# A change to a kernel

A Trainium2 kernel in raw Bass. Each change is traced through the code before it is run; then its result is given, and at the end why.

## The inputs

From the reference program:

~~~python
kernel_name = 'mk_dlrm_tower_d1_rec_r8_a0dd41'
~~~

The reference program's inputs, by name, type and shape:

~~~text
r_dense_t: float32 [2048, 256]
ids: int32 [2048, 26]
tbl_0: float32 [1000, 64]
tbl_1: float32 [1000, 64]
tbl_2: float32 [1250, 64]
tbl_3: float32 [1000, 64]
tbl_4: float32 [1250, 64]
tbl_5: float32 [125000, 64]
tbl_6: float32 [1250, 64]
tbl_7: float32 [1000, 64]
tbl_8: float32 [12500, 64]
tbl_9: float32 [1250, 64]
tbl_10: float32 [1000, 64]
tbl_11: float32 [1250, 64]
tbl_12: float32 [125000, 64]
tbl_13: float32 [1000, 64]
tbl_14: float32 [1000, 64]
tbl_15: float32 [1250, 64]
tbl_16: float32 [12500, 64]
tbl_17: float32 [125000, 64]
tbl_18: float32 [1000, 64]
tbl_19: float32 [12500, 64]
tbl_20: float32 [1250, 64]
tbl_21: float32 [1000, 64]
tbl_22: float32 [1000, 64]
tbl_23: float32 [1250, 64]
tbl_24: float32 [1000, 64]
tbl_25: float32 [1250, 64]
W_top1: float32 [768, 512]
b_top1: float32 [512]
W_top2: float32 [512, 256]
b_top2: float32 [256]
W_top3: float32 [256, 1]
L0_rec_Wd: float32 [128, 256]
L0_rec_gd: float32 [128]
L0_rec_bd: float32 [128]
L0_rec_Ws: float32 [128, 64]
L0_rec_gs: float32 [128]
L0_rec_bs: float32 [128]
L0_rec_Wsi: float32 [32, 26]
L0_rec_gsi: float32 [32]
L0_rec_bsi: float32 [32]
L0_rec_Wl: float32 [512, 528]
L0_rec_gl: float32 [512]
L0_rec_bl: float32 [512]
~~~

## The kernel

This version passes the check below.

~~~python
from contextlib import ExitStack
import concourse.bass as bass
from concourse import mybir
F32 = mybir.dt.float32
I32 = mybir.dt.int32
F32R = mybir.dt.float32r
ALU = mybir.AluOpType
ACT = mybir.ActivationFunctionType
AX_X = mybir.AxisListType.X
P = 128
BATCH = 2048
N_TABLES = 26
D_SPARSE = 64
D_DENSE = 256
E = 128
PROJ = 32
MAXD = 512
DIMS_IN_USE = 384
TOP1 = 512
TOP2 = 256
EPS = 1e-5
TILES = BATCH // P
QUAD = 4
GROUPS = P // QUAD
CHUNKS = 8
GPC = GROUPS // CHUNKS
SLOTS = GPC * QUAD
ROWS = QUAD * N_TABLES
MIX_K = ROWS + 1
BLOCKS = P * N_TABLES // P // 2
ZCOLS = PROJ + 2
EXTRA = 66
CONST_ROW = 64
ZK = DIMS_IN_USE // P
DK = D_DENSE // P
BATCHES = [(0, 4), (4, 7), (7, 10), (10, 13)]
LAST_PAIR = TILES // 2 - 1
PAIR_Q = 8
PAIR_CHUNKS = 5
PAIR_PARTS = [(0, 16, 0, 0, 0), (16, 16, 0, 1, 0), (8, 16, 8, 2, 0), (24, 8, 8, 3, 0), (24, 8, 24, 3, 64),
              (16, 16, 16, 4, 0)]
ZQ = PAIR_CHUNKS + 1
PAIR_PARTS.append((0, PROJ, PROJ, PAIR_CHUNKS, 0))
ZS_PARTS = [(0, 3), (3, ZQ)]
LAST_ON_POOL = [(j, cc) for j in range(QUAD) for cc in range(ZQ) if j == 3 or (j == 2 and cc >= 3)]
ZS_DMAS = [QUAD * sum(lo <= cc < hi for _, _, _, cc, _ in PAIR_PARTS) for lo, hi in ZS_PARTS]
LAST_POOL_DMAS = [sum(lo <= cc < hi and (j, cc) in LAST_ON_POOL for _, _, _, cc, _ in PAIR_PARTS for j in range(QUAD))
                  for lo, hi in ZS_PARTS]
WL_STEPS = {0: (0, 1), 1: (2, 3), 2: (4, 5)}
TOP1_PAIRS = [(mo, kc) for mo in range(TOP1 // P) for kc in range(ZK + DK)]
TOP1_STEPS = {5: TOP1_PAIRS[:7], 6: TOP1_PAIRS[7:14], 7: TOP1_PAIRS[14:]}
def at_least(count):
    return max(count, 0) if isinstance(count, int) else count
def columns():
    at, where = 0, {}
    for name, n in (("gp", PAIR_CHUNKS), ("bp", PAIR_CHUNKS), ("gq", PAIR_CHUNKS), ("bq", PAIR_CHUNKS), ("share", PAIR_CHUNKS), ("gd", 1), ("bd", 1), ("gl", ZK), ("bl", ZK),
                    ("b1", TOP1 // P), ("b2", TOP2 // P), ("w3", TOP2 // P), ("gx", 1), ("bx", 1), ("one", 1)):
        where[name] = (at, at + n)
        at += n
    return where, at
def dlrm_tower(nc, rows, ids, row_offsets, dense, ws, mix, bs_row, gs_rows, wd, wl_pairs, wl_x, pick_p, pick_q, ident,
               cols, w1, w2, y):
    where, n_cols = columns()
    with ExitStack() as ctx:
        def sb(name, shape, dt=F32):
            return ctx.enter_context(nc.sbuf_tensor(name, shape, dt))
        def bank(name):
            return ctx.enter_context(nc.psum_tensor(name, [P, 512], F32))
        def sem(name):
            return ctx.enter_context(nc.semaphore(name))
        col = sb("col_sb", [P, n_cols])
        ident_sb = sb("ident_sb", [P, P])
        pick_p_sb = sb("pick_p_sb", [P, PAIR_CHUNKS, PROJ])
        pick_q_sb = sb("pick_q_sb", [P, PAIR_CHUNKS, PROJ])
        offs = sb("offs_sb", [P, N_TABLES])
        ws_sb = sb("ws_sb", [P, 2, E])
        ws_hi = sb("ws_hi", [P, 2, E], F32R)
        ws_lo = sb("ws_lo", [P, 2, E], F32R)
        ws_mean = sb("ws_mean", [P, 2])
        mix_sb = sb("mix_sb", [MIX_K, QUAD, PROJ])
        mix_mean = sb("mix_mean", [ROWS, QUAD])
        mix_sum = sb("mix_sum", [1, P])
        gs_sb = sb("gs_sb", [ROWS, E])
        wd_sb = sb("wd_sb", [P, DK, E])
        wl_raw = sb("wl_raw", [P, PAIR_CHUNKS, MAXD])
        wl_hi = sb("wl_hi", [P, ZQ, MAXD], F32R)
        wl_lo = sb("wl_lo", [P, ZQ, MAXD], F32R)
        wlx_raw = sb("wlx_raw", [PROJ, MAXD])
        wl_extra = sb("wl_extra", [EXTRA, MAXD])
        gain_p = sb("gain_p", [P, PAIR_CHUNKS])
        offset_p = sb("offset_p", [P, PAIR_CHUNKS])
        pair_gain = sb("pair_gain", [P, PAIR_CHUNKS])
        sum_p = sb("sum_p", [P, PAIR_CHUNKS])
        sum_q = sb("sum_q", [P, PAIR_CHUNKS])
        sum_pq = sb("sum_pq", [P, PAIR_CHUNKS])
        fold_z = sb("fold_z", [P, PAIR_CHUNKS, EXTRA])
        fold_x = sb("fold_x", [PROJ, EXTRA])
        w1_sb = sb("w1_sb", [P, ZK + DK, TOP1])
        w2_sb = sb("w2_sb", [P, TOP1 // P, TOP2])
        ones = sb("ones_sb", [P, 1])
        zero_one = sb("zero_one", [P, 2])
        eps = sb("eps_sb", [P, 1])
        ids_raw = sb("ids_raw", [P, 2, N_TABLES], I32)
        idx = sb("idx_sb", [P, 2, N_TABLES], I32)
        emb = [sb(f"emb{b}", [P, BLOCKS, 2, D_SPARSE]) for b in range(2)]
        gate = sb("gate", [1, 2])
        table_row = sb("table_row", [P, 1])
        gate_dve = sb("gate_dve", [1, 1])
        emb_hi = sb("emb_hi", [P, BLOCKS * P], F32R)
        emb_lo = sb("emb_lo", [P, BLOCKS * P], F32R)
        y0sq = sb("y0sq", [ROWS, 2, GPC, E])
        ss = sb("ss_sb", [ROWS, 2, GPC])
        sd0 = sb("sd0_sb", [ROWS, 2, GPC])
        r0 = sb("r0_sb", [ROWS, 2, GPC])
        y0s = [sb(f"y0s{b}", [MIX_K, GPC, E]) for b in range(2)]
        y1sq = sb("y1sq", [P, SLOTS, PROJ])
        v1 = sb("v1_sb", [P, SLOTS])
        sd1 = sb("sd1_sb", [P, SLOTS])
        r1 = sb("r1_sb", [P, SLOTS])
        nbuf = [sb(f"nbuf{b}", [P, SLOTS, ZCOLS]) for b in range(2)]
        zt = [sb(f"zt{b}", [P, ZCOLS, GROUPS]) for b in range(2)]
        zs = [sb(f"zs{b}", [P, ZQ, P]) for b in range(2)]
        dense_x = [sb(f"dense_x{b}", [P, DK, P]) for b in range(2)]
        x_stats = sb("x_stats", [P, 6])
        x_mv = sb("x_mv", [P, 2])
        x_sd = sb("x_sd", [P, 1])
        x_r = sb("x_r", [P, 1])
        xn = sb("xn_sb", [P, E])
        x_sums = sb("x_sums", [EXTRA, P])
        x_t = [sb(f"x_t{b}", [P, P]) for b in range(2)]
        o_stats = sb("o_stats", [P, 6])
        o_mv = sb("o_mv", [P, 2])
        o_sd = sb("o_sd", [P, 1])
        o_r = sb("o_r", [P, 1])
        zn = sb("zn_sb", [P, DIMS_IN_USE])
        zs_hi = sb("zs_hi", [P, ZQ, P], F32R)
        zs_lo = sb("zs_lo", [P, ZQ, P], F32R)
        top_in = sb("top_in", [P, ZK + DK, P])
        h1 = sb("h1_sb", [P, TOP1 // P, P])
        h2 = sb("h2_sb", [P, TOP2 // P, P])
        y_rows = sb("y_rows", [1, TILES, P])
        p_emb = bank("p_emb")
        p_y0 = [bank(f"p_y0_{b}") for b in range(2)]
        p_y1 = [bank(f"p_y1_{b}") for b in range(2)]
        p_z = bank("p_z")
        p_out = bank("p_out")
        p_x = p_out[:, 0:P]
        p_mlp = bank("p_mlp")
        def c(name, i=0, p0=0, p1=P):
            return col[p0:p1, where[name][0] + i:where[name][0] + i + 1]
        offs_in = sem("offs_in")
        weights_in = sem("weights_in")
        picks_in = sem("picks_in")
        late_weights_in = sem("late_weights_in")
        top_weights_in = sem("top_weights_in")
        mix_sum_in = sem("mix_sum_in")
        ids_in = [sem(f"ids_in{b}") for b in range(2)]
        idx_ready = sem("idx_ready")
        gate_passed = sem("gate_passed")
        rows_in = [[sem(f"rows_in{b}_{i}") for i in range(BLOCKS)] for b in range(2)]
        emb_tp = sem("emb_tp")
        emb_hi_ready = sem("emb_hi_ready")
        emb_lo_ready = sem("emb_lo_ready")
        ws_hi_ready = sem("ws_hi_ready")
        ws_lo_ready = sem("ws_lo_ready")
        y0_ready = sem("y0_ready")
        ss_ready = sem("ss_ready")
        sd0_ready = sem("sd0_ready")
        r0_ready = sem("r0_ready")
        y0s_ready = sem("y0s_ready")
        y1_ready = sem("y1_ready")
        sq_ready = sem("sq_ready")
        v1_ready = sem("v1_ready")
        sd1_ready = sem("sd1_ready")
        r1_ready = sem("r1_ready")
        n_ready = sem("n_ready")
        z_ready = sem("z_ready")
        zt_ready = sem("zt_ready")
        zs_in = [[sem(f"zs_in{b}_{part}") for part in range(2)] for b in range(2)]
        last_z_in = [sem(f"last_z_in{part}") for part in range(2)]
        dense_x_in = [sem(f"dense_x_in{b}") for b in range(2)]
        dense_m_in = sem("dense_m_in")
        x_mm = sem("x_mm")
        x_sd_ready = sem("x_sd_ready")
        x_step = sem("x_step")
        xn_ready = sem("xn_ready")
        xt_tp = sem("xt_tp")
        x_ready = sem("x_ready")
        sx_mm = sem("sx_mm")
        sx_ready = sem("sx_ready")
        sums_placed = sem("sums_placed")
        out_mm = sem("out_mm")
        o_step = sem("o_step")
        o_sd_ready = sem("o_sd_ready")
        zn_ready = sem("zn_ready")
        z_tp = sem("z_tp")
        z_t_ready = sem("z_t_ready")
        top1_mm = sem("top1_mm")
        zs_hi_ready = sem("zs_hi_ready")
        zs_lo_ready = sem("zs_lo_ready")
        h1_ready = sem("h1_ready")
        top2_mm = sem("top2_mm")
        h2_ready = sem("h2_ready")
        top3_mm = sem("top3_mm")
        y_ready = sem("y_ready")
        y_out = sem("y_out")
        gate_set = sem("gate_set")
        constants_set = sem("constants_set")
        mean_step = sem("mean_step")
        centred = sem("centred")
        mix_sum_mm = sem("mix_sum_mm")
        mix_sum_ready = sem("mix_sum_ready")
        fold_step = sem("fold_step")
        fold_ready = sem("fold_ready")
        fold_mm = sem("fold_mm")
        wl_scaled = sem("wl_scaled")
        wl_extra_ready = sem("wl_extra_ready")
        wl_hi_ready = sem("wl_hi_ready")
        wl_lo_ready = sem("wl_lo_ready")
        SMALL_LOADS, LATE_LOADS, TOP_LOADS = 8, 2, 2
        block = ctx.enter_context(nc.Block())
        def tile_no(it, b):
            return it * 2 + b
        def exists(t):
            return 0 <= t < TILES if isinstance(t, int) else True
        def is_chunk(s):
            return 0 <= s < TILES * CHUNKS if isinstance(s, int) else True
        def finishes(t):
            return exists(t) and not (isinstance(t, int) and t == TILES - 2)
        def walk(engine, pair):
            pair(0)
            pair(1)
            with engine.Fori(2, LAST_PAIR) as it:
                pair(it)
            pair(LAST_PAIR)
            pair(LAST_PAIR + 1)
            pair(LAST_PAIR + 2)
        @block.sync
        def _(sp):
            sp.dma_start(ids_raw[:, 0, :], ids[0]).then_inc(ids_in[0], 16)
            sp.dma_start(offs[:], row_offsets).then_inc(offs_in, 16)
            sp.dma_start(ws_sb[:], ws).then_inc(weights_in, 16)
            sp.dma_start(ident_sb[:], ident).then_inc(weights_in, 16)
            sp.dma_start(ids_raw[:, 1, :], ids[1]).then_inc(ids_in[1], 16)
            sp.dma_start(mix_sb[0:ROWS], mix).then_inc(weights_in, 16)
            sp.dma_start(wd_sb[:], wd).then_inc(weights_in, 16)
            sp.dma_start(dense_x[0][:], dense[0]).then_inc(dense_x_in[0], 16)
            sp.dma_start(col[:], cols).then_inc(weights_in, 16)
            sp.dma_start(gs_sb[:], gs_rows).then_inc(weights_in, 16)
            for b in range(2):
                sp.dma_start(y0s[b][ROWS:MIX_K], bs_row).then_inc(weights_in, 16)
            sp.dma_start(pick_p_sb[:], pick_p).then_inc(picks_in, 16)
            sp.dma_start(pick_q_sb[:], pick_q).then_inc(picks_in, 16)
            sp.dma_start(wlx_raw[:], wl_x).then_inc(late_weights_in, 16)
            sp.dma_start(wl_raw[:], wl_pairs).then_inc(late_weights_in, 16)
            sp.dma_start(w1_sb[:], w1).then_inc(top_weights_in, 16)
            sp.dma_start(w2_sb[:], w2).then_inc(top_weights_in, 16)
            sp.wait_ge(mix_sum_ready, 1)
            sp.dma_start(mix_sb[ROWS:MIX_K], mix_sum[:].rearrange("o (j p) -> o j p", j=QUAD)).then_inc(mix_sum_in, 16)
            def tile(it, b):
                t = tile_no(it, b)
                if exists(t - 2):
                    sp.wait_ge(top1_mm, at_least(t - 2))
                    sp.dma_start(top_in[:, ZK:ZK + DK, :], dense[t - 2]).then_inc(dense_m_in, 16)
                if exists(t + 1):
                    sp.wait_ge(x_mm, at_least(t))
                    sp.dma_start(dense_x[1 - b][:], dense[t + 1]).then_inc(dense_x_in[1 - b], 16)
                if exists(t + 2):
                    sp.wait_ge(idx_ready, at_least(t + 1))
                    sp.dma_start(ids_raw[:, b, :], ids[t + 2]).then_inc(ids_in[b], 16)
                if exists(t - 1):
                    sp.wait_ge(zt_ready, at_least(t * CHUNKS))
                    for p0, n_p, q0, cc, row in PAIR_PARTS:
                        n_q = PAIR_Q if cc < PAIR_CHUNKS else 2
                        part = 0 if cc < ZS_PARTS[0][1] else 1
                        for j in range(QUAD):
                            if not exists(t) and (j, cc) in LAST_ON_POOL:
                                continue
                            sp.dma_start(zs[1 - b][row:row + n_p * n_q, cc, 32 * j:32 * j + 32],
                                         zt[1 - b][32 * j + p0:32 * j + p0 + n_p, q0:q0 + n_q, :]
                                         ).then_inc(zs_in[1 - b][part], 16)
            def pair(it):
                for b in range(2):
                    tile(it, b)
            walk(sp, pair)
            sp.wait_ge(y_ready, TILES)
            sp.dma_start(y, y_rows[:]).then_inc(y_out, 16)
            sp.wait_ge(y_out, 16)
        @block.gpsimd
        def _(pool):
            def tile(it, b):
                t = tile_no(it, b)
                if not exists(t):
                    return
                pool.wait_ge(gate_set, 1)
                pool.wait_ge(idx_ready, at_least(t + 1))
                pool.wait_ge(gate_passed, at_least(t))
                nc.gpsimd.tensor_tensor(gate[:, 1:2], gate[:, 0:1], gate[:, 0:1], ALU.add).then_inc(gate_passed, 1)
                for i in range(BLOCKS):
                    for h in range(2):
                        blk = h * BLOCKS + i
                        nc.gpsimd.indirect_dma_start(
                            emb[b][:, i, h, :], None, rows,
                            bass.IndirectOffsetOnAxis(ap=idx[:, b, blk:blk + 1], axis=0),
                        ).then_inc(rows_in[b][i], 16)
            def pair(it):
                for b in range(2):
                    tile(it, b)
            walk(pool, pair)
            pool.wait_ge(zt_ready, TILES * CHUNKS)
            b = (TILES - 1) % 2
            for p0, n_p, q0, cc, row in PAIR_PARTS:
                n_q = PAIR_Q if cc < PAIR_CHUNKS else 2
                part = 0 if cc < ZS_PARTS[0][1] else 1
                for j in range(QUAD):
                    if (j, cc) in LAST_ON_POOL:
                        pool.dma_start(zs[b][row:row + n_p * n_q, cc, 32 * j:32 * j + 32],
                                       zt[b][32 * j + p0:32 * j + p0 + n_p, q0:q0 + n_q, :]
                                       ).then_inc(last_z_in[part], 16)
        @block.tensor
        def _(pe):
            def embed_transposes(t, b, q):
                lo, hi = BATCHES[q]
                pe.wait_ge(emb_lo_ready, at_least(t * 4 + q))
                for i in range(lo, hi):
                    pe.wait_ge(rows_in[b][i], at_least((t - b) * 16 + 32))
                    last = nc.tensor.transpose(p_emb[:, (i - lo) * P:(i - lo + 1) * P],
                                               emb[b][:, i, :, :].rearrange("p h d -> p (h d)"), ident_sb[:])
                last.then_inc(emb_tp, 1)
            def x_matmul(t, b):
                pe.wait_ge(dense_x_in[b], at_least((t - b) * 8 + 16))
                if not isinstance(t, int) or t >= 3:
                    pe.wait_ge(zn_ready, t - 2)
                elif t == 2:
                    pe.wait_ge(wl_extra_ready, 1)
                for kc in range(DK):
                    last = nc.tensor.matmul(p_x, dense_x[b][:, kc, :], wd_sb[:, kc, :],
                                            start=kc == 0, stop=kc == DK - 1)
                last.then_inc(x_mm, 1)
            def fold_matmul(k):
                if k == 0:
                    pe.wait_ge(late_weights_in, 16 * LATE_LOADS)
                    pe.wait_ge(fold_ready, 1)
                    pe.wait_ge(sx_ready, 2)
                for cc in range(2 * k, min(2 * k + 2, PAIR_CHUNKS)):
                    nc.tensor.matmul(p_out[0:EXTRA, :], fold_z[:, cc, :], wl_raw[:, cc, :], start=cc == 0, stop=False)
                if k == 2:
                    nc.tensor.matmul(p_out[0:EXTRA, :], fold_x[:], wlx_raw[:], start=False, stop=True
                                     ).then_inc(fold_mm, 1)
            def wl_matmul(t, k):
                if k == 0:
                    sums = min(t + 3, TILES) if isinstance(t, int) else t + 3
                    pe.wait_ge(sx_ready, sums)
                    pe.wait_ge(zs_lo_ready, at_least(2 * t + 1))
                    pe.wait_ge(zn_ready, at_least(t))
                    pe.wait_ge(wl_lo_ready, 1)
                if k == 1:
                    pe.wait_ge(zs_lo_ready, at_least(2 * t + 2))
                for cc in WL_STEPS[k]:
                    n = P if cc < PAIR_CHUNKS else EXTRA
                    for z, w in ((zs_hi, wl_hi), (zs_hi, wl_lo), (zs_lo, wl_hi)):
                        last = nc.tensor.matmul(p_out[:], z[0:n, cc, :], w[0:n, cc, :],
                                                start=cc == 0 and z is zs_hi and w is wl_hi,
                                                stop=cc == ZQ - 1 and z is zs_lo)
                if k == 2:
                    last.then_inc(out_mm, 1)
            def x_transpose(t):
                pe.wait_ge(xn_ready, t + 1)
                nc.tensor.transpose(p_x, xn[:], ident_sb[:]).then_inc(xt_tp, 1)
            def x_sum(t, b):
                pe.wait_ge(x_ready, t + 1)
                nc.tensor.matmul(p_out[CONST_ROW:CONST_ROW + 2, 0:P], zero_one[:], x_t[b][:],
                                 start=True, stop=True, tile_position=(0, CONST_ROW)).then_inc(sx_mm, 1)
            pe.wait_ge(centred, 2)
            nc.tensor.matmul(p_mlp[0:1, 0:P], ones[0:ROWS, :], mix_sb[0:ROWS].rearrange("r j p -> r (j p)"),
                             start=True, stop=True).then_inc(mix_sum_mm, 1)
            pe.wait_ge(weights_in, 16 * SMALL_LOADS)
            x_matmul(0, 0)
            x_transpose(0)
            x_sum(0, 0)
            embed_transposes(0, 0, 0)
            pe.wait_ge(mix_sum_in, 16)
            pe.wait_ge(ws_lo_ready, 1)
            def top2_matmul(t):
                pe.wait_ge(h1_ready, at_least(t + 1))
                for mo in range(TOP2 // P):
                    for kc in range(TOP1 // P):
                        last = nc.tensor.matmul(p_mlp[:, mo * P:(mo + 1) * P], w2_sb[:, kc, mo * P:(mo + 1) * P],
                                                h1[:, kc, :], start=kc == 0, stop=kc == TOP1 // P - 1)
                last.then_inc(top2_mm, 1)
            def top3_matmul(t):
                pe.wait_ge(h2_ready, at_least(t + 1))
                for kc in range(TOP2 // P):
                    last = nc.tensor.matmul(p_mlp[0:1, 0:P], c("w3", kc), h2[:, kc, :],
                                            start=kc == 0, stop=kc == TOP2 // P - 1)
                last.then_inc(top3_mm, 1)
            def z_matmul(s, k):
                m = (k - 3) % 2
                pe.wait_ge(n_ready, at_least(s + 1))
                pe.wait_ge(zt_ready, at_least(s))
                for g in range(GPC):
                    for j in range(QUAD):
                        slot = QUAD * g + j
                        last = nc.tensor.matmul(p_z[32 * j:32 * j + 32, g * ZCOLS:(g + 1) * ZCOLS],
                                                nbuf[m][:, slot, 0:PROJ], nbuf[m][:, slot, :],
                                                start=True, stop=True, tile_position=(0, 32 * j))
                last.then_inc(z_ready, 1)
            def step(it, b, k):
                t = tile_no(it, b)
                s = t * CHUNKS + k
                if k % 2 == 1 and k < 7 and exists(t):
                    embed_transposes(t, b, (k + 1) // 2)
                if k == 7 and exists(t + 1):
                    embed_transposes(t + 1, 1 - b, 0)
                if k == 5 and exists(t - 2):
                    pe.wait_ge(zn_ready, at_least(t - 1))
                    pe.wait_ge(y_ready, at_least(t - 2))
                    for kc in range(ZK):
                        last = nc.tensor.transpose(p_mlp[:, kc * P:(kc + 1) * P], zn[:, kc * P:(kc + 1) * P],
                                                   ident_sb[:])
                    last.then_inc(z_tp, 1)
                if is_chunk(s - 2):
                    m = k % 2
                    pe.wait_ge(y0s_ready, at_least(s - 1))
                    pe.wait_ge(n_ready, at_least(s - 3))
                    for g in range(GPC):
                        last = nc.tensor.matmul(p_y1[m][:, g * P:(g + 1) * P], y0s[m][:, g, :],
                                                mix_sb[:].rearrange("r j p -> r (j p)"), start=True, stop=True)
                    last.then_inc(y1_ready, 1)
                if is_chunk(s):
                    pe.wait_ge(emb_lo_ready, at_least(t * 4 + k // 2 + 1))
                    pe.wait_ge(y0s_ready, at_least(s - 1))
                    for g2 in range(2):
                        g = 2 * k + g2
                        for x, w in ((emb_hi, ws_hi), (emb_hi, ws_lo), (emb_lo, ws_hi)):
                            last = nc.tensor.matmul(p_y0[k % 2][0:ROWS, g2 * 256:(g2 + 1) * 256],
                                                    x[:, ROWS * g:ROWS * (g + 1)],
                                                    w[:].rearrange("p h e -> p (h e)"),
                                                    start=x is emb_hi and w is ws_hi, stop=x is emb_lo)
                    last.then_inc(y0_ready, 1)
                if k == 7 and exists(t + 1):
                    x_sum(t + 1, 1 - b)
                if is_chunk(s - 3) and not exists(t):
                    z_matmul(s - 3, k)
                if k < 3 and exists(t - 2):
                    wl_matmul(t - 2, k)
                if k == 3 and finishes(t - 3):
                    top2_matmul(t - 3)
                if k == 4 and finishes(t - 3):
                    top3_matmul(t - 3)
                if k >= 5 and exists(t - 2):
                    if k == 5:
                        pe.wait_ge(z_t_ready, at_least(t - 1))
                        pe.wait_ge(dense_m_in, at_least((t - 1) * 16))
                        pe.wait_ge(top_weights_in, 16 * TOP_LOADS)
                    for mo, kc in TOP1_STEPS[k]:
                        last = nc.tensor.matmul(p_mlp[:, mo * P:(mo + 1) * P], w1_sb[:, kc, mo * P:(mo + 1) * P],
                                                top_in[:, kc, :], start=kc == 0, stop=kc == ZK + DK - 1)
                    if k == 7:
                        last.then_inc(top1_mm, 1)
                if k == 6 and exists(t + 1):
                    x_transpose(t + 1)
                if k == 7 and isinstance(t, int) and t == TILES:
                    top2_matmul(TILES - 2)
                    top3_matmul(TILES - 2)
                if k < 3 and isinstance(t, int) and t == 1:
                    fold_matmul(k)
                if is_chunk(s - 3) and exists(t):
                    z_matmul(s - 3, k)
                if k == 4 and exists(t + 1):
                    x_matmul(t + 1, 1 - b)
            def pair(it):
                for b in range(2):
                    for k in range(CHUNKS):
                        step(it, b, k)
            walk(pe, pair)
        @block.scalar
        def _(act):
            def embed_copy(t, q):
                lo, hi = BATCHES[q]
                act.wait_ge(emb_tp, at_least(t * 4 + q + 1))
                act.wait_ge(y0_ready, at_least((t - 1) * CHUNKS + 2 * q + 3))
                nc.scalar.copy(emb_hi[:, lo * P:hi * P], p_emb[:, 0:(hi - lo) * P]).then_inc(emb_hi_ready, 1)
            def x_root(t):
                act.wait_ge(x_step, at_least(t * 3 + 2))
                nc.scalar.activation(x_sd[:], x_mv[:, 1:2], ACT.Sqrt, bias=eps[:]).then_inc(x_sd_ready, 1)
            def x_copy(t, b):
                act.wait_ge(xt_tp, at_least(t + 1))
                act.wait_ge(n_ready, at_least((t - 1) * CHUNKS))
                act.wait_ge(sx_mm, at_least(t - 1))
                nc.scalar.activation(x_t[b][:], p_x, ACT.Identity, scale=c("gd"),
                                     bias=c("bd")).then_inc(x_ready, 1)
            def x_sum_copy(t):
                act.wait_ge(sx_mm, t + 1)
                act.wait_ge(sums_placed, at_least(t))
                nc.scalar.activation(x_sums[CONST_ROW:EXTRA, :], p_out[CONST_ROW:EXTRA, 0:P], ACT.Identity,
                                     bias=c("one", 0, CONST_ROW, EXTRA)).then_inc(sx_ready, 1)
            def x_sum_place(t, b):
                act.wait_ge(sx_ready, t + 1)
                act.wait_ge(zs_lo_ready, at_least(2 * (t - 1)))
                nc.scalar.copy(zs[b][CONST_ROW:EXTRA, ZQ - 1, :], x_sums[CONST_ROW:EXTRA, :]).then_inc(sums_placed, 1)
            act.wait_ge(constants_set, 1)
            nc.scalar.activation(table_row[:], eps[:], ACT.Sqrt)
            act.wait_ge(weights_in, 16 * SMALL_LOADS)
            act.wait_ge(centred, 1)
            nc.scalar.copy(ws_hi[:], ws_sb[:]).then_inc(ws_hi_ready, 1)
            x_root(0)
            x_copy(0, 0)
            x_sum_copy(0)
            embed_copy(0, 0)
            def prepare_weights(k):
                if k == 3:
                    act.wait_ge(fold_mm, 1)
                    nc.scalar.copy(wl_extra[:], p_out[0:EXTRA, :]).then_inc(wl_extra_ready, 1)
                if k == 4:
                    act.wait_ge(wl_scaled, 1)
                    act.wait_ge(wl_extra_ready, 1)
                    for cc in range(PAIR_CHUNKS):
                        nc.scalar.copy(wl_hi[:, cc, :], wl_raw[:, cc, :])
                    nc.scalar.copy(wl_hi[0:EXTRA, PAIR_CHUNKS, :], wl_extra[:]).then_inc(wl_hi_ready, 1)
            def h1_relu(t):
                act.wait_ge(top1_mm, at_least(t + 1))
                for mo in range(TOP1 // P):
                    last = nc.scalar.activation(h1[:, mo, :], p_mlp[:, mo * P:(mo + 1) * P], ACT.Relu,
                                                bias=c("b1", mo))
                last.then_inc(h1_ready, 1)
            def h2_relu(t):
                act.wait_ge(top2_mm, at_least(t + 1))
                for mo in range(TOP2 // P):
                    last = nc.scalar.activation(h2[:, mo, :], p_mlp[:, mo * P:(mo + 1) * P], ACT.Relu,
                                                bias=c("b2", mo))
                last.then_inc(h2_ready, 1)
            def y_copy(t):
                act.wait_ge(top3_mm, at_least(t + 1))
                nc.scalar.copy(y_rows[:, t, :], p_mlp[0:1, 0:P]).then_inc(y_ready, 1)
            def z_copy(it, b, k):
                s = tile_no(it, b) * CHUNKS + k
                kz, bz = (k - 3) % CHUNKS, b if k >= 3 else 1 - b
                act.wait_ge(z_ready, at_least(s - 2))
                if kz == 0:
                    for part in range(2):
                        act.wait_ge(zs_in[b][part], at_least(it * (16 * ZS_DMAS[part])))
                nc.scalar.copy(zt[bz][:, :, GPC * kz:GPC * (kz + 1)].rearrange("p q g -> p g q"),
                               p_z[:, 0:GPC * ZCOLS].rearrange("p (g q) -> p g q", g=GPC)).then_inc(zt_ready, 1)
            def step(it, b, k):
                t = tile_no(it, b)
                s = t * CHUNKS + k
                if k % 2 == 1 and k < 7 and exists(t):
                    embed_copy(t, (k + 1) // 2)
                if k == 7 and exists(t + 1):
                    embed_copy(t + 1, 0)
                if k == 5 and exists(t - 2):
                    act.wait_ge(z_tp, at_least(t - 1))
                    for kc in range(ZK):
                        last = nc.scalar.activation(top_in[:, kc, :], p_mlp[:, kc * P:(kc + 1) * P], ACT.Identity,
                                                    scale=c("gl", kc), bias=c("bl", kc))
                    last.then_inc(z_t_ready, 1)
                if is_chunk(s - 2):
                    m = k % 2
                    act.wait_ge(y1_ready, at_least(s - 1))
                    nc.scalar.activation(y1sq[:].rearrange("e s p -> e (s p)"), p_y1[m][:], ACT.Square
                                         ).then_inc(sq_ready, 1)
                if is_chunk(s):
                    m = k % 2
                    act.wait_ge(y0_ready, at_least(s + 1))
                    for g in range(GPC):
                        last = nc.scalar.activation(y0sq[:, m, g, :], p_y0[m][0:ROWS, g * E:(g + 1) * E], ACT.Square,
                                                    accum_out=ss[:, m, g:g + 1])
                    last.then_inc(ss_ready, 1)
                    act.wait_ge(ss_ready, at_least(s + 1))
                    nc.scalar.activation(sd0[:, m, :], ss[:, m, :], ACT.Sqrt, bias=eps[0:ROWS], scale=1.0 / E
                                         ).then_inc(sd0_ready, 1)
                if k == 4 and finishes(t - 3):
                    y_copy(t - 3)
                if is_chunk(s - 2):
                    act.wait_ge(v1_ready, at_least(s - 1))
                    nc.scalar.activation(sd1[:], v1[:], ACT.Sqrt, bias=eps[:], scale=1.0 / PROJ
                                         ).then_inc(sd1_ready, 1)
                if k == 5 and exists(t + 1):
                    x_root(t + 1)
                if k == 3 and exists(t - 2):
                    act.wait_ge(o_step, at_least((t - 2) * 3 + 2))
                    nc.scalar.activation(o_sd[:], o_mv[:, 1:2], ACT.Sqrt, bias=eps[:]).then_inc(o_sd_ready, 1)
                if k == 1 and exists(t):
                    x_sum_place(t, b)
                if is_chunk(s - 3) and not exists(t):
                    z_copy(it, b, k)
                if k == 0 and finishes(t - 3):
                    h1_relu(t - 3)
                if k == 3 and finishes(t - 3):
                    h2_relu(t - 3)
                if k == 7 and isinstance(t, int) and t == TILES:
                    h1_relu(TILES - 2)
                    h2_relu(TILES - 2)
                    y_copy(TILES - 2)
                if k in (6, 7) and exists(t - 1):
                    part = k - 6
                    lo, hi = ZS_PARTS[part]
                    if exists(t):
                        act.wait_ge(zs_in[1 - b][part], at_least((it + b) * (16 * ZS_DMAS[part])))
                    else:
                        act.wait_ge(zs_in[1 - b][part], 16 * (TILES // 2 * ZS_DMAS[part] - LAST_POOL_DMAS[part]))
                        act.wait_ge(last_z_in[part], 16 * LAST_POOL_DMAS[part])
                    if part == 0:
                        act.wait_ge(out_mm, at_least(t - 1))
                    else:
                        act.wait_ge(sums_placed, at_least(t))
                    nc.scalar.copy(zs_hi[:, lo:hi, :], zs[1 - b][:, lo:hi, :]).then_inc(zs_hi_ready, 1)
                if k == 6 and exists(t + 1):
                    x_copy(t + 1, 1 - b)
                if k == 7 and exists(t + 1):
                    x_sum_copy(t + 1)
                if is_chunk(s - 3) and exists(t):
                    z_copy(it, b, k)
                if isinstance(t, int) and t == 1:
                    prepare_weights(k)
            def pair(it):
                for b in range(2):
                    for k in range(CHUNKS):
                        step(it, b, k)
            walk(act, pair)
        @block.vector
        def _(dve):
            def x_statistics(t):
                dve.wait_ge(x_mm, at_least(t + 1))
                nc.vector.bn_stats(x_stats[:], p_x).then_inc(x_step, 1)
                dve.wait_ge(x_step, at_least(t * 3 + 1))
                nc.vector.memset(gate_dve[:], 0.0)
                nc.vector.bn_aggr(x_mv[:], x_stats[:]).then_inc(x_step, 1)
            def x_norm(t):
                dve.wait_ge(x_sd_ready, at_least(t + 1))
                nc.vector.reciprocal(x_r[:], x_sd[:]).then_inc(x_step, 1)
                dve.wait_ge(x_step, at_least(t * 3 + 3))
                dve.wait_ge(xt_tp, at_least(t))
                nc.vector.tensor_scalar(xn[:], p_x, x_mv[:, 0:1], x_r[:], ALU.subtract, ALU.mult
                                        ).then_inc(xn_ready, 1)
            def out_statistics(t):
                dve.wait_ge(out_mm, at_least(t + 1))
                nc.vector.bn_stats(o_stats[:], p_out[:]).then_inc(o_step, 1)
                dve.wait_ge(o_step, at_least(t * 3 + 1))
                nc.vector.memset(gate_dve[:], 0.0)
                nc.vector.bn_aggr(o_mv[:], o_stats[:]).then_inc(o_step, 1)
            def out_norm(t):
                dve.wait_ge(o_sd_ready, at_least(t + 1))
                nc.vector.reciprocal(o_r[:], o_sd[:]).then_inc(o_step, 1)
                dve.wait_ge(o_step, at_least(t * 3 + 3))
                nc.vector.tensor_scalar(zn[:], p_out[:, 0:DIMS_IN_USE], o_mv[:, 0:1], o_r[:],
                                        ALU.subtract, ALU.mult).then_inc(zn_ready, 1)
            def embed_rest(t, q):
                lo, hi = BATCHES[q]
                dve.wait_ge(emb_hi_ready, at_least(t * 4 + q + 1))
                nc.vector.tensor_tensor(emb_lo[:, lo * P:hi * P], p_emb[:, 0:(hi - lo) * P],
                                        emb_hi[:, lo * P:hi * P].bitcast(F32), ALU.subtract).then_inc(emb_lo_ready, 1)
            def indices(b):
                nc.vector.tensor_tensor(idx[:, b, :], ids_raw[:, b, :], offs[:], ALU.add).then_inc(idx_ready, 1)
            nc.vector.memset(gate[:], 0.0).then_inc(gate_set, 1)
            dve.wait_ge(ids_in[0], 16)
            dve.wait_ge(offs_in, 16)
            indices(0)
            nc.vector.memset(eps[:], EPS)
            nc.vector.memset(ones[:], 1.0)
            nc.vector.memset(zero_one[:, 0:1], 0.0)
            nc.vector.memset(zero_one[:, 1:2], 1.0)
            for m in range(2):
                nc.vector.memset(nbuf[m][:, :, PROJ + 1:ZCOLS], 1.0)
                nc.vector.memset(zs[m][:, ZQ - 1, :], 0.0)
            nc.vector.memset(fold_z[:], 0.0)
            nc.vector.memset(fold_x[:], 0.0).then_inc(constants_set, 1)
            dve.wait_ge(ids_in[1], 16)
            indices(1)
            dve.wait_ge(weights_in, 16 * SMALL_LOADS)
            nc.vector.reduce_sum(ws_mean[:], ws_sb[:], axis=AX_X).then_inc(mean_step, 1)
            nc.vector.reduce_sum(mix_mean[:], mix_sb[0:ROWS], axis=AX_X).then_inc(mean_step, 1)
            dve.wait_ge(mean_step, 2)
            nc.vector.tensor_scalar(ws_mean[:], ws_mean[:], 1.0 / E, None, ALU.mult).then_inc(mean_step, 1)
            nc.vector.tensor_scalar(mix_mean[:], mix_mean[:], 1.0 / PROJ, None, ALU.mult).then_inc(mean_step, 1)
            dve.wait_ge(mean_step, 4)
            nc.vector.tensor_tensor(ws_sb[:], ws_sb[:], ws_mean[:].unsqueeze(2).to_broadcast([P, 2, E]),
                                    ALU.subtract).then_inc(centred, 1)
            nc.vector.tensor_tensor(mix_sb[0:ROWS], mix_sb[0:ROWS],
                                    mix_mean[:].unsqueeze(2).to_broadcast([ROWS, QUAD, PROJ]),
                                    ALU.subtract).then_inc(centred, 1)
            dve.wait_ge(ws_hi_ready, 1)
            nc.vector.tensor_tensor(ws_lo[:], ws_sb[:], ws_hi[:].bitcast(F32), ALU.subtract).then_inc(ws_lo_ready, 1)
            dve.wait_ge(mix_sum_mm, 1)
            nc.vector.tensor_copy(mix_sum[:], p_mlp[0:1, 0:P]).then_inc(mix_sum_ready, 1)
            def fold_gains():
                share = col[:, where["share"][0]:where["share"][1]]
                gq = col[:, where["gq"][0]:where["gq"][1]]
                bq = col[:, where["bq"][0]:where["bq"][1]]
                nc.vector.tensor_tensor(gain_p[:], col[:, where["gp"][0]:where["gp"][1]], share, ALU.mult
                                        ).then_inc(fold_step, 1)
                nc.vector.tensor_tensor(offset_p[:], col[:, where["bp"][0]:where["bp"][1]], share, ALU.mult
                                        ).then_inc(fold_step, 1)
                dve.wait_ge(fold_step, 2)
                nc.vector.tensor_tensor(pair_gain[:], gain_p[:], gq, ALU.mult).then_inc(fold_step, 1)
                nc.vector.tensor_tensor(sum_p[:], gain_p[:], bq, ALU.mult).then_inc(fold_step, 1)
                nc.vector.tensor_tensor(sum_q[:], offset_p[:], gq, ALU.mult).then_inc(fold_step, 1)
                nc.vector.tensor_tensor(sum_pq[:], offset_p[:], bq, ALU.mult).then_inc(fold_step, 1)
                dve.wait_ge(fold_step, 6)
                dve.wait_ge(picks_in, 32)
                for cc in range(PAIR_CHUNKS):
                    nc.vector.tensor_scalar(fold_z[:, cc, 1:2 * PROJ:2], pick_p_sb[:, cc, :], sum_p[:, cc:cc + 1],
                                            None, ALU.mult).then_inc(fold_step, 1)
                    nc.vector.tensor_scalar(fold_z[:, cc, CONST_ROW:CONST_ROW + 1], sum_pq[:, cc:cc + 1],
                                            float(E), None, ALU.mult).then_inc(fold_step, 1)
                dve.wait_ge(fold_step, 6 + 2 * PAIR_CHUNKS)
                for cc in range(PAIR_CHUNKS):
                    nc.vector.scalar_tensor_tensor(fold_z[:, cc, 1:2 * PROJ:2], pick_q_sb[:, cc, :],
                                                   sum_q[:, cc:cc + 1], fold_z[:, cc, 1:2 * PROJ:2],
                                                   ALU.mult, ALU.add)
                nc.vector.tensor_scalar(fold_x[:, 0:2 * PROJ:2], ident_sb[0:PROJ, 0:PROJ], c("gx", 0, 0, PROJ),
                                        None, ALU.mult)
                nc.vector.tensor_copy(fold_x[:, CONST_ROW + 1:EXTRA], c("bx", 0, 0, PROJ)).then_inc(fold_ready, 1)
            def prepare_weights(k):
                if k == 3:
                    dve.wait_ge(fold_mm, 1)
                    for cc in range(PAIR_CHUNKS):
                        last = nc.vector.tensor_scalar(wl_raw[:, cc, :], wl_raw[:, cc, :], pair_gain[:, cc:cc + 1],
                                                       None, ALU.mult)
                    last.then_inc(wl_scaled, 1)
                if k in (5, 6):
                    dve.wait_ge(wl_hi_ready, 1)
                    for cc in range(3) if k == 5 else range(3, PAIR_CHUNKS):
                        nc.vector.tensor_tensor(wl_lo[:, cc, :], wl_raw[:, cc, :], wl_hi[:, cc, :].bitcast(F32),
                                                ALU.subtract)
                if k == 6:
                    nc.vector.tensor_tensor(wl_lo[0:EXTRA, PAIR_CHUNKS, :], wl_extra[:],
                                            wl_hi[0:EXTRA, PAIR_CHUNKS, :].bitcast(F32), ALU.subtract
                                            ).then_inc(wl_lo_ready, 1)
            x_statistics(0)
            x_norm(0)
            fold_gains()
            embed_rest(0, 0)
            def step(it, b, k):
                t = tile_no(it, b)
                s = t * CHUNKS + k
                if is_chunk(s - 2):
                    dve.wait_ge(sq_ready, at_least(s - 1))
                    nc.vector.reduce_sum(v1[:], y1sq[:], axis=AX_X).then_inc(v1_ready, 1)
                if k % 2 == 1 and k < 7 and exists(t):
                    embed_rest(t, (k + 1) // 2)
                if k == 7 and exists(t + 1):
                    embed_rest(t + 1, 0)
                if k == 3 and exists(t - 2):
                    out_statistics(t - 2)
                if k == 5 and exists(t + 1):
                    x_statistics(t + 1)
                if is_chunk(s):
                    m = k % 2
                    dve.wait_ge(sd0_ready, at_least(s + 1))
                    nc.vector.reciprocal(r0[:, m, :], sd0[:, m, :]).then_inc(r0_ready, 1)
                    dve.wait_ge(r0_ready, at_least(s + 1))
                    dve.wait_ge(y1_ready, at_least(s - 1))
                    for g in range(GPC):
                        last = nc.vector.scalar_tensor_tensor(y0s[m][0:ROWS, g, :], p_y0[m][0:ROWS, g * E:(g + 1) * E],
                                                              r0[:, m, g:g + 1], gs_sb[:], ALU.mult, ALU.mult)
                    last.then_inc(y0s_ready, 1)
                if is_chunk(s - 2):
                    m = k % 2
                    kn, bn = (k - 2) % CHUNKS, b if k >= 2 else 1 - b
                    dve.wait_ge(z_ready, at_least(s - 3))
                    if kn == 0:
                        dve.wait_ge(x_ready, at_least(t + 1))
                    dve.wait_ge(sd1_ready, at_least(s - 1))
                    nc.vector.reciprocal(r1[:], sd1[:]).then_inc(r1_ready, 1)
                    nc.vector.tensor_copy(
                        nbuf[m][:, :, PROJ].rearrange("e (g j) -> e g j", j=QUAD),
                        x_t[bn][:].rearrange("e (j g) -> e g j", j=QUAD)[:, GPC * kn:GPC * (kn + 1), :])
                    dve.wait_ge(r1_ready, at_least(s - 1))
                    nc.vector.tensor_tensor(nbuf[m][:, :, 0:PROJ],
                                            p_y1[m][:].rearrange("e (s p) -> e s p", p=PROJ),
                                            r1[:].unsqueeze(2).to_broadcast([P, SLOTS, PROJ]), ALU.mult
                                            ).then_inc(n_ready, 1)
                if k == 3 and exists(t - 2):
                    out_norm(t - 2)
                if k == 5 and exists(t + 1):
                    x_norm(t + 1)
                if k == 6 and exists(t + 2):
                    dve.wait_ge(ids_in[b], at_least((it + 2) * 16))
                    dve.wait_ge(emb_tp, at_least(t * 4 + 4))
                    indices(b)
                if k in (6, 7) and exists(t - 1):
                    part = k - 6
                    lo, hi = ZS_PARTS[part]
                    dve.wait_ge(zs_hi_ready, at_least(2 * (t - 1) + part + 1))
                    nc.vector.tensor_tensor(zs_lo[:, lo:hi, :], zs[1 - b][:, lo:hi, :],
                                            zs_hi[:, lo:hi, :].bitcast(F32), ALU.subtract).then_inc(zs_lo_ready, 1)
                if isinstance(t, int) and t == 1:
                    prepare_weights(k)
            def pair(it):
                for b in range(2):
                    for k in range(CHUNKS):
                        step(it, b, k)
            walk(dve, pair)
def lay_out(inputs):
    import numpy as np
    a = {k: np.asarray(v) for k, v in inputs.items()}
    tables = [a[f"tbl_{n}"] for n in range(N_TABLES)]
    first = np.cumsum([0] + [x.shape[0] for x in tables[:-1]])
    flat = np.arange(2 * BLOCKS * P).reshape(2 * BLOCKS, P).T
    q = np.arange(PROJ)
    w = {k: a["L0_rec_" + k] for k in ("Wd", "gd", "bd", "Ws", "gs", "bs", "Wsi", "gsi", "bsi", "Wl", "gl", "bl")}
    out = {
        "rows": np.concatenate(tables, axis=0),
        "ids": a["ids"].reshape(TILES, 2 * BLOCKS, P).transpose(0, 2, 1),
        "row_offsets": first[flat % N_TABLES].astype(np.float32),
    }
    d = a["r_dense_t"].reshape(TILES, 2, GROUPS // 2, QUAD, DK, P)
    out["dense"] = d.transpose(0, 5, 4, 3, 2, 1).reshape(TILES, P, DK, P)
    ws = np.zeros((2, D_SPARSE, 2, E), np.float32)
    mix = np.zeros((QUAD, N_TABLES, QUAD, PROJ), np.float32)
    for h in range(2):
        ws[h, :, h, :] = w["Ws"].T
    for j in range(QUAD):
        mix[j, :, j, :] = w["Wsi"].T
    out["ws"] = ws.reshape(P, 2, E)
    out["mix"] = mix.reshape(ROWS, QUAD, PROJ)
    out["bs_row"] = np.tile(w["bs"], GPC).reshape(1, GPC, E)
    out["gs_rows"] = np.tile(w["gs"], (ROWS, 1))
    out["wd"] = w["Wd"].T.reshape(DK, P, E).transpose(1, 0, 2)
    pi, pj = np.tril_indices(PROJ + 1, k=-1)
    pairs = np.zeros((PROJ + 1, PROJ + 1, MAXD), np.float32)
    pairs[pi, pj] = w["Wl"].T
    pairs[pj, pi] = w["Wl"].T
    at_p = np.zeros((PAIR_CHUNKS, P), int)
    at_q = np.zeros((PAIR_CHUNKS, P), int)
    for p0, n_p, q0, cc, row in PAIR_PARTS[:-1]:
        pq = np.arange(n_p * PAIR_Q)
        at_p[cc, row:row + len(pq)] = p0 + pq // PAIR_Q
        at_q[cc, row:row + len(pq)] = q0 + pq % PAIR_Q
    share = np.where(at_p // PAIR_Q == at_q // PAIR_Q, 0.5, 1.0).astype(np.float32)
    out["wl_pairs"] = pairs[1:, 1:][at_p, at_q].transpose(1, 0, 2)
    out["wl_x"] = pairs[1:, 0]
    out["pick_p"] = np.eye(PROJ, dtype=np.float32)[at_p].transpose(1, 0, 2)
    out["pick_q"] = np.eye(PROJ, dtype=np.float32)[at_q].transpose(1, 0, 2)
    out["ident"] = np.eye(P, dtype=np.float32)
    down = lambda v: v.reshape(-1, P).T
    out["cols"] = np.concatenate([
        w["gsi"][at_p].T, w["bsi"][at_p].T, w["gsi"][at_q].T, w["bsi"][at_q].T, share.T,
        w["gd"][:, None], w["bd"][:, None], down(w["gl"][:DIMS_IN_USE]), down(w["bl"][:DIMS_IN_USE]),
        down(a["b_top1"]), down(a["b_top2"]), down(a["W_top3"][:, 0]),
        np.tile(w["gsi"], QUAD)[:, None], np.tile(w["bsi"], QUAD)[:, None],
        np.eye(P, dtype=np.float32)[:, CONST_ROW:CONST_ROW + 1]], axis=1)
    w1 = np.concatenate([a["W_top1"][:DIMS_IN_USE], a["W_top1"][MAXD:]], axis=0)
    out["w1"] = w1.reshape(ZK + DK, P, TOP1).transpose(1, 0, 2)
    out["w2"] = a["W_top2"].reshape(TOP1 // P, P, TOP2).transpose(1, 0, 2)
    return {k: np.ascontiguousarray(v) for k, v in out.items()}
def kernel(**inputs):
    import numpy as np
    import concourse.bacc as bacc
    from concourse.bass_utils import run_bass_kernel_spmd
    nc = bacc.Bacc("TRN2", target_bir_lowering=False, num_devices=1)
    arrays, args = {}, {}
    for name, a in lay_out(inputs).items():
        arrays[f"in_{name}"] = a
        args[name] = nc.dram_tensor(f"in_{name}", a.shape, mybir.dt.from_np(a.dtype), kind="ExternalInput").ap()
    y = nc.dram_tensor("out_y", (1, TILES, P), F32, kind="ExternalOutput").ap()
    dlrm_tower(nc, *args.values(), y)
    r = run_bass_kernel_spmd(nc, [arrays], core_ids=[0])
    got = np.asarray(r.results[0]["out_y"]).reshape(TILES, QUAD, GROUPS // 2, 2)
    return np.ascontiguousarray(got.transpose(0, 3, 2, 1).reshape(BATCH, 1))
~~~

## The check

Each version is built for the chip and then run in the instruction-level simulator with its race detector on. The run must end, and the outputs must be finite and agree with the reference within bounds. A version can fail by a data race, a semaphore race, a deadlock, NaN or inf, wrong values, a read of memory that it has not written, or a refusal by the build. The simulator fills memory that was never written with NaN and refuses most reads of bytes that still belong to an earlier tile.

## Change 1, to the kernel above

~~~diff
--- before.py
+++ after.py
@@ -213,7 +213,6 @@
         fold_step = sem("fold_step")
         fold_ready = sem("fold_ready")
         fold_mm = sem("fold_mm")
-        wl_scaled = sem("wl_scaled")
         wl_extra_ready = sem("wl_extra_ready")
         wl_hi_ready = sem("wl_hi_ready")
         wl_lo_ready = sem("wl_lo_ready")
@@ -508,15 +507,17 @@
             x_copy(0, 0)
             x_sum_copy(0)
             embed_copy(0, 0)
-            def prepare_weights(k):
-                if k == 3:
+            def prepare_weights(t, k):
+                if t == 0 and 2 <= k < 2 + PAIR_CHUNKS:
+                    cc = k - 2
+                    act.wait_ge(late_weights_in, 16 * LATE_LOADS)
+                    act.wait_ge(fold_ready, 1)
+                    nc.scalar.activation(wl_hi[:, cc, :], wl_raw[:, cc, :], ACT.Copy, scale=pair_gain[:, cc:cc + 1]
+                                         ).then_inc(wl_hi_ready, 1)
+                if t == 1 and k == 3:
                     act.wait_ge(fold_mm, 1)
                     nc.scalar.copy(wl_extra[:], p_out[0:EXTRA, :]).then_inc(wl_extra_ready, 1)
-                if k == 4:
-                    act.wait_ge(wl_scaled, 1)
                     act.wait_ge(wl_extra_ready, 1)
-                    for cc in range(PAIR_CHUNKS):
-                        nc.scalar.copy(wl_hi[:, cc, :], wl_raw[:, cc, :])
                     nc.scalar.copy(wl_hi[0:EXTRA, PAIR_CHUNKS, :], wl_extra[:]).then_inc(wl_hi_ready, 1)
             def h1_relu(t):
                 act.wait_ge(top1_mm, at_least(t + 1))
@@ -612,8 +613,8 @@
                     x_sum_copy(t + 1)
                 if is_chunk(s - 3) and exists(t):
                     z_copy(it, b, k)
-                if isinstance(t, int) and t == 1:
-                    prepare_weights(k)
+                if isinstance(t, int) and t < 2:
+                    prepare_weights(t, k)
             def pair(it):
                 for b in range(2):
                     for k in range(CHUNKS):
@@ -712,26 +713,17 @@
                 nc.vector.tensor_scalar(fold_x[:, 0:2 * PROJ:2], ident_sb[0:PROJ, 0:PROJ], c("gx", 0, 0, PROJ),
                                         None, ALU.mult)
                 nc.vector.tensor_copy(fold_x[:, CONST_ROW + 1:EXTRA], c("bx", 0, 0, PROJ)).then_inc(fold_ready, 1)
-            def prepare_weights(k):
-                if k == 3:
-                    dve.wait_ge(fold_mm, 1)
-                    for cc in range(PAIR_CHUNKS):
-                        last = nc.vector.tensor_scalar(wl_raw[:, cc, :], wl_raw[:, cc, :], pair_gain[:, cc:cc + 1],
-                                                       None, ALU.mult)
-                    last.then_inc(wl_scaled, 1)
-                if k in (5, 6):
-                    dve.wait_ge(wl_hi_ready, 1)
-                    for cc in range(3) if k == 5 else range(3, PAIR_CHUNKS):
-                        nc.vector.tensor_tensor(wl_lo[:, cc, :], wl_raw[:, cc, :], wl_hi[:, cc, :].bitcast(F32),
-                                                ALU.subtract)
-                if k == 6:
+            def prepare_weights(t, k):
+                if t == 0 and 3 <= k < 3 + PAIR_CHUNKS:
+                    cc = k - 3
+                    dve.wait_ge(wl_hi_ready, cc + 1)
+                    nc.vector.scalar_tensor_tensor(wl_lo[:, cc, :], wl_raw[:, cc, :], pair_gain[:, cc:cc + 1],
+                                                   wl_hi[:, cc, :].bitcast(F32), ALU.mult, ALU.subtract)
+                if t == 1 and k == 4:
+                    dve.wait_ge(wl_hi_ready, ZQ)
                     nc.vector.tensor_tensor(wl_lo[0:EXTRA, PAIR_CHUNKS, :], wl_extra[:],
                                             wl_hi[0:EXTRA, PAIR_CHUNKS, :].bitcast(F32), ALU.subtract
                                             ).then_inc(wl_lo_ready, 1)
-            x_statistics(0)
-            x_norm(0)
-            fold_gains()
-            embed_rest(0, 0)
             def step(it, b, k):
                 t = tile_no(it, b)
                 s = t * CHUNKS + k
@@ -786,8 +778,8 @@
                     dve.wait_ge(zs_hi_ready, at_least(2 * (t - 1) + part + 1))
                     nc.vector.tensor_tensor(zs_lo[:, lo:hi, :], zs[1 - b][:, lo:hi, :],
                                             zs_hi[:, lo:hi, :].bitcast(F32), ALU.subtract).then_inc(zs_lo_ready, 1)
-                if isinstance(t, int) and t == 1:
-                    prepare_weights(k)
+                if isinstance(t, int) and t < 2:
+                    prepare_weights(t, k)
             def pair(it):
                 for b in range(2):
                     for k in range(CHUNKS):
~~~

### Trace

**Step 1. The diff, hunk by hunk.**
- Hunk 1 drops the semaphore `wl_scaled`.
- Hunk 2, on the Scalar queue: `prepare_weights(t, k)` fills `wl_hi[:, cc, :]` from `wl_raw` with `scale=pair_gain[:, cc:cc + 1]` at t = 0, k = 2..6, one `wl_hi_ready` each. The `wl_extra` part moves wholly to t = 1, k = 3.
- Hunk 3: its call now runs for `t < 2`.
- Hunk 4, on the Vector queue: the in-place scaling of `wl_raw` goes. `wl_lo` now comes from a `scalar_tensor_tensor` at t = 0, k = 3..7, and the last piece at t = 1, k = 4 after `dve.wait_ge(wl_hi_ready, ZQ)`. The same hunk also removes four calls: `x_statistics(0)`, `x_norm(0)`, `fold_gains()`, `embed_rest(0, 0)`.
- Hunk 5: the Vector call runs for `t < 2`.

**Step 2. `wl_scaled`.** It had one increment in the old Vector code and one wait in the old Scalar code. Both are gone with the definition, so no name dangles.

**Step 3. Counts of `wl_hi_ready`.** Scalar gives 1..5 at t = 0, k = 2, 3, 4, 5, 6, and the sixth at t = 1, k = 3. Vector waits cc + 1 = 1 at k = 3, 3 at k = 5, 5 at k = 7, then ZQ = 6 at t = 1, k = 4. The counts agree, and all increments come from one engine in queue order.

**Step 4. Is `wl_raw` in conflict?** With the in-place write gone, the DMA is the only writer. `fold_matmul` waits `late_weights_in` for 32 on TensorE, and the new Scalar code waits `act.wait_ge(late_weights_in, 16 * LATE_LOADS)`. The Vector read follows through `wl_hi_ready`. Only reads meet there, so dropping the Vector wait on `fold_mm` harms nothing.

**Step 5. Operands of the new instructions.** In Scalar's, input [128, 512] F32 in SBUF, scale [128, 1] in SBUF, output F32R in SBUF. The Trainium skill's ScalarE page allows a per-partition pointer scale. It also says the Copy id gets special operand handling, without saying that this forbids a pointer scale, so a small doubt about the build remains. In Vector's, two SBUF tensors and one pointer scalar all start at partition 0, so the quadrant hazard does not arise.

**Step 6. Who writes `pair_gain` before the first read?** The only writer is `nc.vector.tensor_tensor(pair_gain[:], gain_p[:], gq, ALU.mult)`, inside `def fold_gains()`. Its only call stood in the removed lines. Is there another in the prologue, in `step`, or in the new `prepare_weights`? The printed Vector block holds none. `fold_ready` is also incremented only in that function, by the `tensor_copy` into `fold_x`. Thus `act.wait_ge(fold_ready, 1)` can never be met; it blocks Scalar before the unwritten bytes are read. TensorE's `pe.wait_ge(fold_ready, 1)` at t = 1 would block too.

**Step 7. Who now does tile 0's statistics?** In `step`, the call is `if k == 5 and exists(t + 1): x_statistics(t + 1)`. The smallest t is 0, so the first tile served is 1. The same holds for `x_norm(t + 1)`. Before the first step, `x_step` therefore has no increment and `xn_ready` stays 0.

**Step 8. Who does `embed_rest(0, 0)`?** `step` calls `embed_rest(t, (k + 1) // 2)` for k = 1, 3, 5, giving q = 1, 2, 3 of tile t, and `embed_rest(t + 1, 0)` at k = 7, first for tile 1. Batch 0 of tile 0 has no owner. TensorE's chunk 0 wait, `emb_lo_ready` ≥ 1, would have needed it.

**Step 9. Running the engines from the start.**
- Vector: `gate_set`, indices 0, constants, indices 1, then the means. `centred` reaches 2. It waits `ws_hi_ready` ≥ 1, which Scalar supplies from `nc.scalar.copy(ws_hi[:], ws_sb[:])` before `x_root(0)`. It then waits `mix_sum_mm` ≥ 1, which TensorE supplies, and issues the `mix_sum` copy. With the four calls gone, it enters `step(0, 0, 0)`: s = 0, s - 2 is no chunk, k is even, so it reaches `dve.wait_ge(sd0_ready, at_least(s + 1))`, that is 1.
- Scalar: after the `ws_hi` copy it enters `x_root(0)`: `act.wait_ge(x_step, at_least(t * 3 + 2))`, value 2. `x_step` is 0. It stops here. Its first `sd0_ready` increment lies in `step(0, 0, 0)`, after this wait.
- TensorE: the `mix_sum` matmul, then `x_matmul(0, 0)`, which gives `x_mm` = 1, then `x_transpose(0)`: `pe.wait_ge(xn_ready, t + 1)`, value 1. It stops.
- Pool: tile 0 waits `idx_ready` ≥ 1, tile 1 waits ≥ 2; both pass and the gathers are issued. Tile 2 wants 3, whose `indices(b)` is at Vector's k = 6 of tile 0. It stops.
- Sync: the loads go out, `mix_sum_ready` passes, `dense[1]`, `ids[2]` and `dense[2]` transfers are considered in turn. For `ids[2]` it wants `idx_ready` ≥ 1, met; for t = 1, `dense[2]` wants `x_mm` ≥ 1, met; next `zt_ready` ≥ 8 is never met. It stops.

**Step 10. Is the cycle certain?** Vector waits for Scalar's `sd0_ready`; Scalar waits for `x_step` ≥ 2, which only Vector raises, and at the earliest at k = 5 of tile 0, behind its own wait. No timing opens this. Scalar's stop in `x_root(0)` comes before `step`, so no new instruction of the diff is ever reached.

**Step 11. Could a race be met before the stop?** The Vector prologue up to the `mix_sum` copy is untouched. `p_x` is now read by nobody and is written once. In the prefix that runs, the diff adds no access, and removals take only the `p_x`, `fold_*` and `p_emb` readers on Vector. Nothing earlier appears.

**Step 12. The tail of the rework, were it reached.** `wl_extra` is copied at t = 1, k = 3 after `fold_mm`, before `x_matmul(2)`, which waits `pe.wait_ge(wl_extra_ready, 1)`, overwrites `p_out`. `wl_lo_ready` gets its single increment from the last Vector instruction. The reordering itself is consistent; the removed calls are the fault.

**Step 13. Weighing.** The one certain event is the circular wait of step 10, with `x_step` stuck at 0 against 2 and `sd0_ready` at 0 against 1. The unwritten `pair_gain` lies behind waits that never pass. A build refusal of the Copy with a pointer scale is only a slight possibility. The forecast is a deadlock in tile 0's start.

Verdict before the run: it deadlocks (chance of passing: 1 in 100).

### Result

The version deadlocked.

~~~text
DeadlockException: Deadlock detected!
simulate(): machine quiescent with 13 timeline(s) still parked — deadlock:
  Core 0: ACT waits for DVE, DVE waits for ACT.
  The program has branches, so an instruction said to be still to come may never run.
  Core 0: ACT is stuck at I-4055 (Activation, kernel.py:485): x_step (Sem165) is 0 and must be >= 2. DVE I-5539 (BNStats, kernel.py:627) would add 1, but comes 51 instructions after I-5462, where DVE is stuck; 20 more instructions would add to it.
  Core 0: DVE is stuck at I-5462 (Reciprocal, kernel.py:744): sd0_ready (Sem143) is 0 and must be >= 1. ACT I-4072 (Activation, kernel.py:572) would add 1, but comes 11 instructions after I-4055, where ACT is stuck; 63 more instructions would add to it.
  Core 0: PL is stuck at I-553 (EventSemaphore, just before kernel.py:297): idx_ready (Sem108) is 2 and must be >= 3. DVE I-5582 (TensorTensor, kernel.py:656) would add 1, but comes 80 instructions after I-5462, where DVE is stuck; 5 more instructions would add to it.
  Core 0: PE is stuck at I-1077 (Matmult, kernel.py:368): xn_ready (Sem166) is 0 and must be >= 1. DVE I-5561 (TensorScalarPtr, kernel.py:636) would add 1, but comes 66 instructions after I-5462,
~~~

## Trying a fix

Steps 7, 8 and 10 found it: ACT holds at x_step 0 against 2, DVE at sd0_ready 0 against 1, because hunk 4 removed x_statistics(0). Its three neighbours, x_norm(0), fold_gains() and embed_rest(0, 0), have no other caller. All four must return, in the old order.

~~~diff
--- before.py
+++ after.py
@@ -725,4 +725,8 @@
                                             wl_hi[0:EXTRA, PAIR_CHUNKS, :].bitcast(F32), ALU.subtract
                                             ).then_inc(wl_lo_ready, 1)
+            x_statistics(0)
+            x_norm(0)
+            fold_gains()
+            embed_rest(0, 0)
             def step(it, b, k):
                 t = tile_no(it, b)
~~~

The calls give x_step 2 before Vector enters step, then xn_ready, fold_ready and emb_lo_ready at 1, and they write pair_gain before Scalar reads it. The run now reaches the new weight code: wl_hi_ready counts 1 to 6 in queue order, each Vector wait follows a Scalar step that is already reachable, and wl_raw is only read. The remaining risk is the Copy with a pointer scale, or its rounding. A pass is likely. Chance of passing: 89 in 100.

The patched version passed the check.

The pass confirms that all four calls together close the deadlock, and that the new weight code builds and stays within bounds; the patched version was not run on a chip. The patch cures the fault and gives up no part of the rework. The calls raise `x_step` to 3 before Vector enters `step`: `x_statistics(0)` gives the 2 that Scalar waits for, and the reciprocal in `x_norm(0)` adds one. The try's "have no other caller" is true of `fold_gains()`, but of `x_norm` for tile 0 only and of `embed_rest` for batch 0 of tile 0 only: `step` calls `x_norm(t + 1)`, `embed_rest(t, (k + 1) // 2)` and `embed_rest(t + 1, 0)`. No call was restored alone.

## Why change 1 failed

The deciding rule comes from the code: an increment that a wait needs must not lie behind a stop that itself depends on that wait. Before the change, the Vector prologue did tile 0's share ahead of `step`, matching the prologues on Scalar and TensorE. A chip would hang too, since the Trainium skill's page on debugging hangs names an unsatisfiable set of semaphore waits as a cause of hangs (not run).

The trace in hindsight. Steps 7, 9 and 10 decided it and hold. Step 9 is loose in one place: its list of Sync transfers names "`dense[1]`, `ids[2]` and `dense[2]`" and omits `ids[3]`, which waits `idx_ready` ≥ 2 and is met. The stop at `zt_ready` ≥ 8 is still right. Step 11 is loose where it says that the removals take only readers: the removed calls also write, among others `pair_gain`, `fold_z` and `emb_lo`. Its conclusion, that no race comes before the stop, stands. The missing `fold_gains()` and `embed_rest(0, 0)` of steps 6 and 8 are further faults, and the patched version has both calls. Its pass also settles step 5's doubt for the build: Copy with a pointer scale is accepted.

To carry over. When a change rewrites a helper that stands beside prologue calls, check that each prologue call survives, and for each one removed find who else raises its semaphores and writes its data before the first wait or read that needs them.
